# A change to a kernel

A Trainium2 kernel in Tile. Each change is traced through the code before it is run; then its result is given, and at the end why.

## The inputs

From the reference program:

~~~python
kernel_name = 'mk_perceiver_d1_seqx_r2_68bc5c'
~~~

The reference program's inputs, by name, type and shape:

~~~text
x: float32 [8, 64, 512]
ctx_1024: float32 [8, 1601, 512]
L0_xattn_W: float32 [512, 512]
L0_xattn_b: float32 [512]
L0_attn_wq: float32 [512, 1024]
L0_attn_wk: float32 [512, 1024]
L0_attn_wv: float32 [512, 1024]
L0_attn_wo: float32 [1024, 512]
L0_attn_proj: float32 [64, 64]
L0_attn_w1: float32 [512, 2048]
L0_attn_b1: float32 [2048]
L0_attn_w2: float32 [2048, 512]
L0_attn_b2: float32 [512]
L0_attn_g1: float32 [512]
L0_attn_beta1: float32 [512]
L0_attn_g2: float32 [512]
L0_attn_beta2: float32 [512]
L0_ffn_w_router: float32 [512, 8]
L0_ffn_w0: float32 [8, 512, 1024]
L0_ffn_w1: float32 [8, 512, 1024]
L0_ffn_wo: float32 [8, 1024, 512]
~~~

## The kernel

This version passes the check below. Parts that the changes do not touch are left out, as marked.

~~~python
from contextlib import ExitStack
import concourse.bass as bass
import concourse.tile as tile
from concourse import mybir
from concourse.masks import make_identity
from concourse._compat import with_exitstack
F32 = mybir.dt.float32
AF = mybir.ActivationFunctionType
ALU = mybir.AluOpType
AX = mybir.AxisListType
P = 128
B, S, D = 8, 64, 512
LK = 1601
NT = B * S // P
KC = D // P
GK = 512
NG = LK // GK
TAIL = LK - NG * GK
SW = -(-LK // 4)
WIDTHS = [min(SW, LK - SW * g) for g in range(4)]
H, DH = 16, 64
FF = 2048
NE, FE = 8, 1024
NQ = 4
FQ = FE // NQ
R = P // NQ
NI = B * S // P
HELD = 8
NBIG = 7
LN_EPS = 1e-5
RING = 13
AHEAD = 6
# ... lines 33 to 59 left out
):
    nc = tc.nc
    const = ctx.enter_context(tc.tile_pool(name="const", bufs=1))
    resid = ctx.enter_context(tc.tile_pool(name="resid", bufs=1))
    ring = ctx.enter_context(tc.tile_pool(name="ring", bufs=RING))
    tails = ctx.enter_context(tc.tile_pool(name="tails", bufs=4))
    small = ctx.enter_context(tc.tile_pool(name="small", bufs=2))
    banks = ctx.enter_context(ExitStack())
    ps = banks.enter_context(tc.tile_pool(name="ps", bufs=4, space=bass.MemoryType.PSUM))
    dram = ctx.enter_context(tc.tile_pool(name="dram", bufs=1, space=bass.MemoryType.DRAM))
    mn_dram = dram.tile([B * S, D + NE], F32, name="mn_dram")
    def mm_bank(name):
        return ps.tile([P, 512], F32, tag="mm", name=name)
    def acc_bank(name):
        return ps.tile([P, 512], F32, tag="acc", name=name)
    xs = resid.tile([P, NT, D], F32, name="xs")
# ... lines 76 to 79 left out
    def stream(key, src):
        order.append((key, src))
    def stream_transposed(t):
        for g, width in enumerate(WIDTHS):
            for h in range(2):
                src = context_t[2 * t + h, D * SW * g : D * (SW * g + width)]
                stream(("ctxT", t, g, h), src.rearrange("(p c k) -> p c k", p=P, c=KC))
    stream_transposed(0)
    for t in range(NT):
        if t + 1 < NT:
            stream_transposed(t + 1)
        for g in range(NG):
            for h in range(2):
                src = context[2 * t + h, g * GK : (g + 1) * GK, :]
                stream(("ctx", t, g, h), src.rearrange("(p c) d -> p c d", c=GK // P))
        for h in range(2):
            stream(("tail", t, h), context[2 * t + h, NG * GK : LK, :])
    def by_rows(w, r):
        return w[r * 512 : (r + 1) * 512, :].rearrange("(c p) n -> p c n", p=P)
    def by_cols(w, n):
        return w[:, n * 512 : (n + 1) * 512].rearrange("(c p) n -> p c n", p=P)
    for n in range(2):
        stream(("wv", n), by_cols(wv, n))
    for n in range(2):
        stream(("wq", n), by_cols(wq, n))
        stream(("wk", n), by_cols(wk, n))
    for r in range(2):
        stream(("wo", r), by_rows(wo, r))
    for n in range(FF // 512):
        stream(("w1", n), by_cols(w1, n))
        stream(("w2", n), by_rows(w2, n))
    for e in range(NE):
# ... lines 112 to 116 left out
    def issue_to(n):
        while issued[0] < min(n, len(order)):
            key, src = order[issued[0]]
            name = "_".join(str(k) for k in key)
            if key[0] == "tail":
                t_ = tails.tile([P, D], F32, tag="tail", name=name)
                nc.sync.dma_start(t_[:TAIL, :], src)
            elif key[0] == "ctxT":
                t_ = ring.tile([P, 4, WIDTHS[key[2]]], F32, tag="ring", name=name)
                nc.sync.dma_start(t_, src)
            else:
                t_ = ring.tile([P, 4, 512], F32, tag="ring", name=name)
                nc.sync.dma_start(t_, src)
            streamed[key] = t_
            issued[0] += 1
    def need(*key):
        issue_to(place[key] + 1 + AHEAD)
        return streamed[key]
    ident = const.tile([P, P], F32, name="ident")
    make_identity(nc, ident)
    eps = const.tile([P, 1], F32, name="eps")
    nc.gpsimd.memset(eps, LN_EPS)
    xb_bc = const.tile([P, D], F32, name="xb_bc")
    nc.gpsimd.dma_start(xb_bc, xb.partition_broadcast(P))
    b2_bc = const.tile([P, D], F32, name="b2_bc")
    nc.gpsimd.dma_start(b2_bc, b2.partition_broadcast(P))
    def columns(v, n, name):
        c = const.tile([P, n], F32, name=name)
        nc.gpsimd.dma_start(c, v.rearrange("(c p) -> p c", p=P))
        return c
    g1_c = columns(g1, KC, "g1_c")
    beta1_c = columns(beta1, KC, "beta1_c")
    g2_c = columns(g2, KC, "g2_c")
    beta2_c = columns(beta2, KC, "beta2_c")
    b1_c = columns(b1, FF // P, "b1_c")
    router = const.tile([P, KC, NE], F32, name="router")
    nc.gpsimd.dma_start(router, w_router.rearrange("(c p) e -> p c e", p=P))
    proj2 = const.tile([P, P], F32, name="proj2")
    nc.gpsimd.memset(proj2, 0.0)
    for r in range(2):
        nc.gpsimd.dma_start(proj2[r * DH : (r + 1) * DH, r * DH : (r + 1) * DH], proj)
    mask = const.tile([P, P], F32, name="mask")
# ... lines 159 to 169 left out
    enum = const.tile([P, NE], F32, name="enum")
    for e in range(NE):
        nc.gpsimd.memset(enum[:, e : e + 1], float(e - NE))
    ones = const.tile([P, P], F32, name="ones")
    nc.gpsimd.memset(ones, 1.0)
    earlier = const.tile([P, P], F32, name="earlier")
    nc.gpsimd.affine_select(
        out=earlier,
        in_=ones,
        compare_op=ALU.is_gt,
        fill=0.0,
# ... lines 181 to 184 left out
    slot = const.tile([P, P], F32, name="slot")
    nc.gpsimd.iota(
        slot, pattern=[[1, P]], base=1, channel_multiplier=0, allow_small_or_imprecise_dtypes=True
    )
    token = const.tile([P, NT], F32, name="token")
    nc.gpsimd.iota(
        token, pattern=[[P, NT]], base=1, channel_multiplier=1, allow_small_or_imprecise_dtypes=True
    )
    spare = const.tile([P, 1], F32, name="spare")
    nc.gpsimd.iota(
        spare, pattern=[[0, 1]], base=B * S, channel_multiplier=1, allow_small_or_imprecise_dtypes=True
    )
    fold = const.tile([P, R], F32, name="fold")
    nc.gpsimd.tensor_tensor(fold, ident[:, 0:R], ident[:, R : 2 * R], ALU.add)
    for q in range(2, NQ):
        nc.gpsimd.tensor_tensor(fold, fold, ident[:, q * R : (q + 1) * R], ALU.add)
    named = const.tile([P, NT, 2], F32, name="named")
    nc.gpsimd.memset(named, 0.0)
    nc.gpsimd.tensor_copy(named[:, :, 0], token)
    number = const.tile([P, NE, NI - 1], F32, name="number")
    nc.gpsimd.iota(
# ... lines 206 to 208 left out
        channel_multiplier=0,
        allow_small_or_imprecise_dtypes=True,
    )
    which_e = const.tile([P, NE, NI - 1], F32, name="which_e")
    nc.gpsimd.iota(
# ... lines 214 to 216 left out
        channel_multiplier=0,
        allow_small_or_imprecise_dtypes=True,
    )
    turn = [0]
    def evacuate(dst, src):
        turn[0] += 1
        if turn[0] % 2:
            nc.vector.tensor_copy(dst, src)
        else:
            nc.scalar.copy(dst, src)
    def layernorm(dst, src, name):
        mv = small.tile([P, NT, 2], F32, tag="mv", name=f"mv_{name}")
        for t in range(NT):
            st = small.tile([P, 6], F32, tag="st", name=f"st_{name}_{t}")
            nc.vector.bn_stats(st, src[:, t, :])
            nc.vector.bn_aggr(mv[:, t, :], st)
        std = small.tile([P, NT], F32, tag="std", name=f"std_{name}")
        nc.scalar.activation(std, mv[:, :, 1], AF.Sqrt, bias=eps)
        rstd = small.tile([P, NT], F32, tag="rstd", name=f"rstd_{name}")
        nc.vector.reciprocal(rstd, std)
        for t in range(NT):
            nc.vector.tensor_scalar(
                dst[:, t, :], src[:, t, :], mv[:, t, 0:1], rstd[:, t : t + 1], ALU.subtract, ALU.mult
            )
    def transposed(dst, src, name, scale=None, shift=None):
        for c in range(KC):
            bank = mm_bank(f"tr_{name}_{c}")
            for t in range(NT):
                nc.tensor.transpose(bank[:, t * P : (t + 1) * P], src[:, t, c * P : (c + 1) * P], ident)
            if scale is None:
                evacuate(dst[:, c, :], bank)
            else:
                nc.vector.tensor_scalar(
                    dst[:, c, :], bank, scale[:, c : c + 1], shift[:, c : c + 1], ALU.mult, ALU.add
                )
    with (
        tc.tile_pool(name="xa", bufs=1) as xa,
        tc.tile_pool(name="xa2", bufs=2) as xa2,
    ):
        w_sb = xa.tile([P, KC, D], F32, tag="w", name="w_sb")
        nc.sync.dma_start(w_sb, xw.rearrange("(c p) h -> p c h", p=P))
        issue_to(AHEAD)
        pn = xa.tile([P, NT, D], F32, tag="pn", name="pn")
        layernorm(pn, xs, "p")
        pb = xa.tile([P, NT], F32, name="pb")
        for t in range(NT):
            prod = xa2.tile([P, D], F32, tag="tmp", name=f"pb_{t}")
# ... lines 264 to 266 left out
        p_t = xa.tile([P, KC, B * S], F32, tag="pT", name="p_t")
        transposed(p_t, pn, "p")
        pw_t = xa.tile([P, KC, B * S], F32, tag="pn", name="pw_t")
# ... lines 270 to 280 left out
        w_t = xa.tile([P, KC, D], F32, tag="pT", name="w_t")
        nc.sync.dma_start(w_t, xw_t.rearrange("(c p) h -> p c h", p=P))
        def key_group(t, g, scores):
# ... lines 284 to 295 left out
            nc.scalar.activation(
                scores[:, g * SW : g * SW + width], sc[:, :width], AF.Identity, bias=pb[:, t : t + 1]
            )
        def attend(t, scores):
            negmax = small.tile([P, 1], F32, tag="negmax", name=f"negmax_{t}")
            nc.vector.tensor_reduce(negmax, scores, AX.X, ALU.max, negate=True)
            rowsum = small.tile([P, 1], F32, tag="rowsum", name=f"rowsum_{t}")
            nc.scalar.activation(scores, scores, AF.Exp, bias=negmax, accum_out=rowsum)
            rinv = small.tile([P, 1], F32, tag="rinv", name=f"rinv_{t}")
            nc.vector.reciprocal(rinv, rowsum)
            yield
            e_t = xa.tile([P, 4 * NG + 1, P], F32, tag="w", name=f"eT_{t}")
            for g in range(NG + 1):
                bank = mm_bank(f"et_{t}_{g}")
                if g < NG:
                    for j in range(4):
                        k = g * GK + j * P
                        nc.tensor.transpose(bank[:, j * P : (j + 1) * P], scores[:, k : k + P], ident)
                    evacuate(e_t[:, 4 * g : 4 * g + 4, :].rearrange("p j q -> p (j q)"), bank)
                else:
                    nc.tensor.transpose(bank[:TAIL, :P], scores[:, NG * GK : LK], ident)
                    evacuate(e_t[:TAIL, 4 * NG, :], bank[:TAIL, :P])
            av = acc_bank(f"av_{t}")
            for g in range(NG):
                for j in range(4):
                    for h in range(2):
                        nc.tensor.matmul(
                            av[h * S : (h + 1) * S, :],
                            e_t[:, 4 * g + j, h * S : (h + 1) * S],
                            need("ctx", t, g, h)[:, j, :],
                            start=(g == 0 and j == 0),
                            stop=False,
                        )
            for h in range(2):
                nc.tensor.matmul(
                    av[h * S : (h + 1) * S, :],
                    e_t[:TAIL, 4 * NG, h * S : (h + 1) * S],
                    need("tail", t, h)[:TAIL, :],
                    start=False,
                    stop=True,
                )
            av_sb = xa2.tile([P, D], F32, tag="tmp", name=f"av_sb_{t}")
            nc.vector.tensor_scalar(av_sb, av, rinv, None, ALU.mult)
            bank = mm_bank(f"avt_{t}")
            for c in range(KC):
                nc.tensor.transpose(bank[:, c * P : (c + 1) * P], av_sb[:, c * P : (c + 1) * P], ident)
            av_t = xa2.tile([P, KC, P], F32, tag="avT", name=f"avT_{t}")
            evacuate(av_t.rearrange("p c q -> p (c q)"), bank)
            o = acc_bank(f"xo_{t}")
            for c in range(KC):
                nc.tensor.matmul(o, av_t[:, c, :], w_t[:, c, :], start=(c == 0), stop=(c == KC - 1))
            o_sb = xa2.tile([P, D], F32, tag="tmp", name=f"o_sb_{t}")
            nc.vector.tensor_tensor(o_sb, o, xb_bc, ALU.add)
            nc.vector.scalar_tensor_tensor(xs[:, t, :], o_sb, 0.0, xs[:, t, :], ALU.max, ALU.add)
            yield
        attending = None
        for t in range(NT):
            scores = xa2.tile([P, LK], F32, tag="scores", name=f"scores_{t}")
            for g in range(len(WIDTHS)):
                key_group(t, g, scores)
                if g == 0 and attending is not None:
                    next(attending)
            attending = attend(t, scores)
            next(attending)
        next(attending)
    moe = ctx.enter_context(tc.tile_pool(name="moe", bufs=1))
    mid = ctx.enter_context(ExitStack())
    xinp = mid.enter_context(tc.tile_pool(name="xinp", bufs=1))
    xin = xinp.tile([P, NT, D], F32, name="xin")
    with (
        tc.tile_pool(name="la", bufs=1) as la,
        tc.tile_pool(name="la2", bufs=2) as la2,
    ):
        layernorm(xin, xs, "xin")
        hn = la.tile([P, NT, D], F32, tag="aT", name="hn")
        layernorm(hn, xin, "h")
        h_t = la.tile([P, KC, B * S], F32, tag="hT", name="h_t")
        transposed(h_t, hn, "h", g1_c, beta1_c)
        v_sb = la.tile([P, NT, H, DH + 1], F32, tag="v", name="v_sb")
        zero = v_sb[:, NT - 1, :, :].rearrange("p h e -> p (h e)")
        nc.gpsimd.memset(zero[:, :D], 0.0)
        nc.gpsimd.dma_start(out[B * S :, :], zero[:, :D])
        table = dram.tile([P, NE * NI, 2], F32, name="table")
        nc.gpsimd.dma_start(table.rearrange("p k two -> p (k two)"), zero[:, : NE * NI * 2])
        nc.gpsimd.memset(v_sb[:, :, :, DH : DH + 1].rearrange("p t h o -> p (t h o)"), 1.0)
        for n in range(2):
            wv_n = need("wv", n)
            for t in range(NT):
                bank = mm_bank(f"v_{n}_{t}")
                for c in range(KC):
                    nc.tensor.matmul(
# ... lines 387 to 392 left out
                evacuate(
                    v_sb[:, t, n * 8 : (n + 1) * 8, 0:DH], bank.rearrange("p (h e) -> p h e", e=DH)
                )
        a_t = la.tile([P, H * DH // P, B * S], F32, tag="aT", name="a_t")
        def features(j, which):
            w = need(which, j // 4)
            bank = mm_bank(f"{which}_{j}")
            for c in range(KC):
                nc.tensor.matmul(
                    bank,
                    w[:, c, (j % 4) * P : (j % 4 + 1) * P],
                    h_t[:, c, :],
                    start=(c == 0),
                    stop=(c == KC - 1),
                )
            lin = la2.tile([P, B * S], F32, tag="lin", name=f"lin_{which}_{j}")
            nc.scalar.copy(lin, bank)
            pr = acc_bank(f"pr_{which}_{j}")
            nc.tensor.matmul(pr, proj2, lin, start=True, stop=True)
            ex = la2.tile([P, B * S], F32, tag="ex", name=f"ex_{which}_{j}")
            nc.vector.tensor_scalar_min(ex, pr, 0.0)
            nc.scalar.activation(ex, ex, AF.Exp)
            phi = la2.tile([P, B * S], F32, tag=f"phi_{which}", name=f"phi_{which}_{j}")
            nc.vector.scalar_tensor_tensor(phi, pr, 0.0, ex, ALU.max, ALU.add)
            return phi
        def heads(j, q, k):
            at = la2.tile([P, NT, P], F32, tag="at", name=f"at_{j}")
            masked = []
            for r in range(2):
                rows = slice(r * DH, (r + 1) * DH)
                bank = mm_bank(f"qk_{j}_{r}")
                for t in range(NT):
                    cols = slice(t * P, (t + 1) * P)
                    nc.tensor.matmul(bank[:, cols], k[rows, cols], q[rows, cols], start=True, stop=True)
                m = la2.tile([P, NT, P], F32, tag="masked", name=f"masked_{j}_{r}")
                nc.vector.tensor_tensor(
                    m,
                    bank.rearrange("p (t q) -> p t q", t=NT),
                    mask[:, None, :].to_broadcast([P, NT, P]),
                    ALU.mult,
                )
                masked.append(m)
            for r in range(2):
                bank = acc_bank(f"num_{j}_{r}")
                num = bank[:, : NT * (DH + 1)].rearrange("p (t e) -> p t e", t=NT)
                for t in range(NT):
                    nc.tensor.matmul(
                        num[:, t, :], masked[r][:, t, :], v_sb[:, t, 2 * j + r, :], start=True, stop=True
                    )
                den = small.tile([P, NT], F32, tag="den", name=f"den_{j}_{r}")
                nc.vector.tensor_scalar_add(den, num[:, :, DH], 1e-6)
                rden = small.tile([P, NT], F32, tag="rden", name=f"rden_{j}_{r}")
                nc.vector.reciprocal(rden, den)
                nc.vector.tensor_tensor(
                    at[:, :, r * DH : (r + 1) * DH],
                    num[:, :, 0:DH],
                    rden[:, :, None].to_broadcast([P, NT, DH]),
                    ALU.mult,
                )
            bank = mm_bank(f"att_{j}")
            for t in range(NT):
                nc.tensor.transpose(bank[:, t * P : (t + 1) * P], at[:, t, :], ident)
            evacuate(a_t[:, j, :], bank)
        before = None
        for j in range(H // 2):
            qk = (features(j, "wq"), features(j, "wk"))
            if before is not None:
                heads(*before)
            before = (j, *qk)
        heads(*before)
        wo_r = [need("wo", r) for r in range(2)]
        nchunk = H * DH // P
        for t in range(NT):
            o = acc_bank(f"wo_{t}")
            for c in range(nchunk):
                nc.tensor.matmul(
                    o,
                    a_t[:, c, t * P : (t + 1) * P],
                    wo_r[c // 4][:, c % 4, :],
                    start=(c == 0),
                    stop=(c == nchunk - 1),
                )
            nc.vector.tensor_tensor(xin[:, t, :], o, xin[:, t, :], ALU.add)
    mlp = mid.enter_context(tc.tile_pool(name="mlp", bufs=1))
    mlp2 = mid.enter_context(tc.tile_pool(name="mlp2", bufs=2))
    if True:
        h2n = mlp.tile([P, NT, D], F32, tag="mn", name="h2n")
        layernorm(h2n, xin, "h2")
        h2_t = mlp.tile([P, KC, B * S], F32, name="h2_t")
        transposed(h2_t, h2n, "h2", g2_c, beta2_c)
        for t in range(NT):
            nc.gpsimd.tensor_tensor(xin[:, t, :], xin[:, t, :], b2_bc, ALU.add)
            nc.gpsimd.tensor_tensor(xs[:, t, :], xs[:, t, :], xin[:, t, :], ALU.add)
    ordered = {
        mybir.EngineType.PE,
        mybir.EngineType.DVE,
        mybir.EngineType.Activation,
        mybir.EngineType.Pool,
    }
    ctx.enter_context(tc.manual_schedule(engines=ordered))
    acc = [acc_bank(f"mlp_{t}") for t in range(NT)]
    def mlp_out(t, f, hid):
        nc.tensor.matmul(
            acc[t],
            hid[:, t * P : (t + 1) * P],
            need("w2", f // 4)[:, f % 4, :],
            start=(f == 0),
            stop=(f == FF // P - 1),
        )
    hids = []
    nf = FF // P
    for f in range(nf):
        w = need("w1", f // 4)
        bank = mm_bank(f"hid_{f}")
        for c in range(KC):
            nc.tensor.matmul(
                bank,
                w[:, c, (f % 4) * P : (f % 4 + 1) * P],
                h2_t[:, c, :],
                start=(c == 0),
                stop=(c == KC - 1),
            )
        hid = mlp2.tile([P, B * S], F32, tag="hid", bufs=HELD + 1, name=f"hid_sb_{f}")
        nc.scalar.activation(hid, bank, AF.Gelu, bias=b1_c[:, f : f + 1])
        hids.append(hid)
        if 0 < f <= nf - HELD:
            for t in range(NT):
                mlp_out(t, f - 1, hids[f - 1])
    warm = mlp.tile([P, 1], F32, name="warm")
    nc.scalar.activation(warm, eps, AF.Sqrt)
    mn = mlp.tile([P, NT, D + NE], F32, tag="mn", name="mn")
    full = [P, NT, NE]
    rank = moe.tile(full, F32, name="rank")
    spot = moe.tile([P, NT, 2], mybir.dt.uint32, name="spot")
    hot = [moe.tile(full, F32, name=f"hot_{k}") for k in range(2)]
    top = [moe.tile([P, NT], F32, name=f"top_{k}") for k in range(2)]
    first = moe.tile([P, NT, 2], F32, name="first")
    member = moe.tile(full, F32, name="member")
    members = moe.tile(full, F32, name="members")
    def finish(t):
        nc.vector.tensor_tensor(xs[:, t, :], acc[t], xs[:, t, :], ALU.add)
        st = small.tile([P, 6], F32, tag="st", name=f"st_m_{t}")
        nc.vector.bn_stats(st, xs[:, t, :])
        mv = small.tile([P, 2], F32, tag="mv1", name=f"mv_m_{t}")
        nc.vector.bn_aggr(mv, st)
        rstd = small.tile([P, 1], F32, tag="rstd1", name=f"rstd_m_{t}")
        nc.scalar.activation(rstd, mv[:, 1:2], AF.Sqrt, bias=eps)
        nc.vector.reciprocal(rstd, rstd)
        nc.vector.tensor_scalar(
            mn[:, t, :D], xs[:, t, :], mv[:, 0:1], rstd, ALU.subtract, ALU.mult
        )
        nc.scalar.dma_start(mn_dram[t * P : (t + 1) * P, :D], mn[:, t, :D])
        nc.gpsimd.dma_start(out[t * P : (t + 1) * P, :], xs[:, t, :])
    def last_chunks(t, part):
        half = HELD // 2
        for f in range(nf - HELD + part * half, nf - HELD + (part + 1) * half):
            mlp_out(t, f, hids[f])
    m_ts = {}
    def turn_m(t):
        bank = mm_bank(f"tr_m_{t}")
        for c in range(KC):
            nc.tensor.transpose(bank[:, c * P : (c + 1) * P], mn[:, t, c * P : (c + 1) * P], ident)
        m_ts[t] = mlp2.tile([P, KC, P], F32, tag="mT", name=f"m_t_{t}")
        nc.scalar.copy(m_ts[t].rearrange("p c q -> p (c q)"), bank)
    def route(t):
        bank = mm_bank(f"router_{t}")
        for c in range(KC):
            nc.tensor.matmul(
                bank[:, :NE], m_ts[t][:, c, :], router[:, c, :], start=(c == 0), stop=(c == KC - 1)
            )
        logits = small.tile([P, NE], F32, tag="logits", name=f"logits_{t}")
        nc.vector.tensor_copy(logits, bank[:, :NE])
        for k in range(2):
            nc.vector.tensor_reduce(top[k][:, t : t + 1], logits, AX.X, ALU.max)
            which = small.tile([P, NE], F32, tag="which", name=f"which_{t}_{k}")
            nc.vector.scalar_tensor_tensor(
                which, logits, top[k][:, t : t + 1], enum, ALU.is_equal, ALU.mult
            )
            nc.vector.tensor_reduce(first[:, t, k : k + 1], which, AX.X, ALU.min)
            nc.vector.tensor_scalar(
                hot[k][:, t, :], enum, first[:, t, k : k + 1], None, ALU.is_equal
            )
            if k == 0:
                nc.vector.scalar_tensor_tensor(
                    logits, hot[0][:, t, :], -3.0e38, logits, ALU.mult, ALU.add
                )
        nc.vector.tensor_tensor(member[:, t, :], hot[0][:, t, :], hot[1][:, t, :], ALU.add)
        if t == 0:
            nc.vector.tensor_copy(members[:, 0, :], member[:, 0, :])
        else:
            nc.vector.tensor_tensor(members[:, t, :], members[:, t - 1, :], member[:, t, :], ALU.add)
    onehots = {}
    def rank_tile(t):
        bank = mm_bank(f"rank_{t}")
        if t > 0:
            nc.tensor.matmul(bank[:, :NE], ones, members[:, t - 1, :], start=True, stop=False)
        nc.tensor.matmul(bank[:, :NE], earlier, member[:, t, :], start=(t == 0), stop=True)
        nc.vector.scalar_tensor_tensor(
            rank[:, t, :], bank[:, :NE], 1.0, member[:, t, :], ALU.add, ALU.mult
        )
        onehots[t] = mlp2.tile([P, P], F32, tag="onehot", name=f"onehot_{t}")
        nc.vector.tensor_scalar(onehots[t], slot[:, :P], rank[:, t, 0:1], None, ALU.is_equal)
    def first_rows(t):
        for c in range(KC):
            nc.tensor.matmul(
                first_bank[:, c * P : (c + 1) * P],
                mn[:, t, c * P : (c + 1) * P],
                onehots[t],
                start=(t == 0 and c == 0),
                stop=(t == NT - 1),
                skip_group_check=True,
            )
    def tabulate(t):
        r = small.tile([P, 2], F32, tag="r", name=f"r_{t}")
        for k in range(2):
            mine = small.tile([P, NE], F32, tag="which", name=f"mine_{t}_{k}")
# ... lines 609 to 611 left out
        over = small.tile([P, 2], F32, tag="over", name=f"over_{t}")
# ... lines 613 to 615 left out
        at = small.tile([P, 2], F32, tag="at", name=f"at_{t}")
# ... lines 617 to 653 left out
    xg_t0 = moe.tile([P, KC, P], F32, name="xgT_first")
# ... lines 655 to 657 left out
    bank = mm_bank("counts")
    nc.tensor.matmul(bank[:, :NE], ones, members[:, NT - 1, :], start=True, stop=True)
    count = moe.tile([P, NE], F32, name="count")
    nc.vector.tensor_copy(count, bank[:, :NE])
    e2 = moe.tile([P, NT], F32, name="e2")
    nc.vector.tensor_tensor(e2, top[1], top[0], ALU.subtract)
    nc.scalar.activation(e2, e2, AF.Exp)
    r1 = moe.tile([P, NT], F32, name="r1")
# ... lines 666 to 670 left out
    hot2g = moe.tile(full, F32, name="hot2g")
# ... lines 672 to 674 left out
    late = moe.tile([P, NE, NI, 2], F32, name="late")
# ... lines 676 to 680 left out
    pse = ctx.enter_context(tc.tile_pool(name="pse", bufs=1, space=bass.MemoryType.PSUM))
    moe2 = ctx.enter_context(tc.tile_pool(name="moe2", bufs=2))
    if True:
        def side_bank(side, name):
            return pse.tile([P, 512], F32, tag=f"mm{side}", bufs=3 - side, name=name)
        def y_bank(side, name):
            return pse.tile([P, 512], F32, tag=f"y{side}", name=name)
        slots, fetched, turned = {}, {}, {}
        def places(who, n, kind):
            src = moe2.tile([P, n], mybir.dt.uint32, tag=f"src_{kind}", name=f"src_{kind}")
            nc.vector.tensor_scalar(src, who, 1.0, 0.0, ALU.subtract, ALU.max)
            none = moe2.tile([P, n], F32, tag=f"none_{kind}", name=f"none_{kind}")
            nc.vector.tensor_scalar(none, who, 0.0, None, ALU.is_equal)
            dst = moe2.tile([P, n], mybir.dt.uint32, tag=f"dst_{kind}", name=f"dst_{kind}")
            nc.vector.scalar_tensor_tensor(dst, none, spare, src, ALU.mult, ALU.add)
            return src, dst
        def fetch(key, n=P, tag="xg", bufs=4):
            tag = tag if n == P else "xg_part"
            xg = moe2.tile([P, D + NE], F32, tag=tag, bufs=bufs, name=f"xg_{key[0]}_{key[1]}")
# ... lines 700 to 710 left out
        def turn_tile(key, n=P):
            xg = fetched[key]
            name = f"xgt_{key[0]}_{key[1]}"
            bank = (y_bank("w", name) if n == P else side_bank(1, name))
            for c in range(KC):
                nc.tensor.transpose(
                    bank[:, c * n : (c + 1) * n], xg[:n, c * P : (c + 1) * P], ident[:n, :n]
                )
            xg_t = moe2.tile([P, KC, n], F32, tag=f"xgT{n}", name=f"xgT_{key[0]}_{key[1]}")
            evacuate(xg_t.rearrange("p c q -> p (c q)"), bank[:, : KC * n])
            turned[key] = xg_t
        def gated(side, bank, name):
            act = moe2.tile([P, FQ], F32, tag=f"act{side}", name=f"act_{name}")
            nc.scalar.activation(act, bank[:, :FQ], AF.Silu)
            hid = moe2.tile([P, FQ], F32, tag=f"mid{side}", name=f"mid_{name}")
            nc.vector.tensor_tensor(hid, bank[:, FQ:], act, ALU.mult)
            return hid
        def hidden_t(side, hid, name):
            bank = side_bank(side, f"ht_{name}")
            for j in range(2):
                nc.tensor.transpose(bank[:, j * P : (j + 1) * P], hid[:, j * P : (j + 1) * P], ident)
            h_t = moe2.tile([P, 2, P], F32, tag=f"hidT{side}", name=f"hidT_{name}")
            evacuate(h_t.rearrange("p j q -> p (j q)"), bank[:, : 2 * P])
            return h_t
        def add_rows(key, y, n, side):
            _, dst, gate = slots[key]
            y_sb = moe2.tile([P, D], F32, tag=f"ysb{side}", bufs=2 - side, name=f"y_sb_{key[0]}_{key[1]}")
# ... lines 738 to 746 left out
            )
        def whole_tile(key, up_of, down_of, between=lambda k: None):
            nm = f"{key[0]}_{key[1]}"
            xg_t = turned[key]
            def up(q):
                bank = side_bank(0, f"up_{nm}_{q}")
                for c in range(KC):
                    nc.tensor.matmul(
                        bank, xg_t[:, c, :], up_of[q][:, c, :], start=(c == 0), stop=(c == KC - 1)
                    )
                return gated(0, bank, f"{nm}_{q}")
            def down(q, h_t):
                w = down_of[q // 2]
                for j in range(2):
                    nc.tensor.matmul(
                        y, h_t[:, j, :], w[:, 2 * (q % 2) + j, :], start=(q + j == 0), stop=(q + j == NQ)
                    )
# ... lines 764 to 780 left out
        def group(e, up_of, down_of):
# ... lines 782 to 804 left out
            parts = moe2.tile([P, D], F32, tag="parts", bufs=1, name=f"parts_{nm}")
# ... lines 806 to 809 left out
        if True:
            def late_places():
                src, dst = places(late[:, :, :, 0].rearrange("p e i -> p (e i)"), NE * NI, "late")
                for e in range(NE):
                    for i in range(2):
                        k = NI * e + i
                        slots[e, i] = (src[:, k : k + 1], dst[:, k : k + 1])
            few = moe.tile([P, NE], F32, name="few")
            more = moe.tile([P, NE, NI - 1], F32, name="more")
            nc.vector.tensor_scalar(more[:, :, 0], count, float(P + R), None, ALU.is_gt)
            nc.vector.scalar_tensor_tensor(few, count, float(P), more[:, :, 0], ALU.is_gt, ALU.subtract)
            few_i = moe.tile([1, NE], mybir.dt.int32, name="few_i")
            nc.vector.tensor_copy(few_i, few[0:1, :])
            counted = "sums of comparisons of the experts' counts of tokens"
            def load_few():
                _, values = nc.values_load_multi_w_load_instructions(
                    few_i, min_val=0, max_val=1, skip_runtime_bounds_check_because=counted
                )
                return values
            nmore = NE * (NI - 1)
            flat = "p e i -> p (e i)"
            control = moe.tile([1, 1 + 2 * NBIG], mybir.dt.int32, name="control")
            def list_big(k):
                if k == 0:
# ... lines 834 to 836 left out
                    while step < nmore:
                        new = moe.tile([P, nmore], F32, name=f"sums_{step}")
# ... lines 839 to 845 left out
                else:
                    by_big = [P, NBIG, nmore]
                    picked = moe.tile(by_big, F32, name="picked")
# ... lines 849 to 857 left out
                    numbers = moe.tile([P, 2 * NBIG], F32, name="numbers")
                    for v, values in enumerate([number, which_e]):
                        found = moe.tile(by_big, F32, name=f"found_{v}")
# ... lines 861 to 867 left out
                    big_e = moe.tile([P, NBIG], F32, name="big_e")
# ... lines 869 to 891 left out
            def prepare_big(j):
                key = ("big", j)
                pairs = moe2.tile([P, 2], F32, tag=f"pairs_{j > 0}", name=f"pairs_{j}")
# ... lines 895 to 898 left out
                mine = moe2.tile([P, NE], F32, tag=f"mine_{j > 0}", name=f"mine_big_{j}")
                gate = moe2.tile([P, 1], F32, tag=f"gate_{j > 0}", name=f"gate_big_{j}")
# ... lines 901 to 910 left out
            def big_tile(j):
# ... lines 912 to 914 left out
                for q in range(NQ):
                    tiles["up", q] = ring.tile([P, 4, 512], F32, tag="ring", name=f"big_up_{j}_{q}")
                    nc.sync.dma_start(tiles["up", q], e_up[e, q].rearrange("o p c n -> p (o c) n"))
                    if q % 2:
                        n = q // 2
                        tiles["wo", n] = ring.tile([P, 4, 512], F32, tag="ring", name=f"big_wo_{j}_{n}")
# ... lines 921 to 933 left out
            for e in range(NE):
                def between(k, e=e):
                    if e == 0 and k == 0:
                        late_places()
                        for key in [(1, 0), (0, 1), (0, 0), (1, 1), (2, 0), (2, 1)]:
                            fetch(key, R if key[1] else P)
                    if k == (2 if e == 0 else 1) and e + 1 < NE:
                        turn_tile((e + 1, 0))
                    if k == 2:
                        turn_tile((e, 1), R)
                    if e == 1 and k < 2:
                        list_big(k)
                up_of = [need("e_up", e, q) for q in range(NQ)]
                down_of = [need("e_wo", e, n) for n in range(2)]
                whole_tile((e, 0), up_of, down_of, between)
                if e == 0:
                    few_of = load_few()
                if 3 <= e + 2 < NE:
                    for i in range(2):
                        fetch((e + 2, i), R if i else P)
                if e == 3:
                    listed["big"], listed["spots"], listed["experts"] = load_big()
                if e == NE - 2:
                    prepare_big(0)
                with tc.If(few_of[e] > 0):
                    group(e, up_of, down_of)
            def all_big(j):
                with tc.If(listed["big"] > j):
                    big_tile(j)
                    if j + 1 < NBIG:
                        all_big(j + 1)
            all_big(0)
_INS = [
# ... lines 967 to 989 left out
_OUTS = [((B * S + P, D), "float32")]
def kernel(**inputs):
    import numpy as _np
    import concourse.bacc as _bacc
    import concourse.tile as _tile
    from concourse import mybir as _mybir
    from concourse.bass_utils import run_bass_kernel_spmd as _run
    nc = _bacc.Bacc("TRN2", target_bir_lowering=False, num_devices=1)
    order = _np.arange(NG * GK).reshape(NG, P, GK // P).transpose(0, 2, 1).reshape(-1)
    order = _np.concatenate([order, _np.arange(NG * GK, LK)])
    by_key = _np.asarray(inputs["ctx_1024"])[:, order, :]
    parts = []
    for g, width in enumerate(WIDTHS):
        part = by_key[:, SW * g : SW * g + width, :].reshape(B, width, KC, P)
        parts.append(part.transpose(0, 3, 2, 1).reshape(B, -1))
    inputs = dict(inputs)
    inputs["ctx_T"] = _np.concatenate(parts, axis=1)
    up = [
        _np.asarray(inputs[f"L0_ffn_w{i}"]).reshape(NE, KC, P, NQ, FQ).transpose(0, 3, 2, 1, 4)
        for i in range(2)
    ]
    inputs["L0_ffn_up"] = _np.concatenate(up, axis=-1)
    inputs["L0_xattn_W_T"] = _np.asarray(inputs["L0_xattn_W"]).T
    arrays, args = {}, []
    for name in _INS:
        a = _np.ascontiguousarray(inputs[name])
        arrays[f"in_{name}_dram"] = a
        args.append(
            nc.dram_tensor(f"in_{name}_dram", a.shape, _mybir.dt.from_np(a.dtype), kind="ExternalInput").ap()
        )
    for i, (shape, dtype) in enumerate(_OUTS):
        dt = _mybir.dt.from_np(_np.dtype(dtype))
        args.append(nc.dram_tensor(f"out_{i}_dram", shape, dt, kind="ExternalOutput").ap())
    with _tile.TileContext(nc) as tc:
        perceiver_kernel(tc, *args)
    r = _run(nc, [arrays], core_ids=[0])
    return r.results[0]["out_0_dram"][: B * S].reshape(B, S, D)
~~~

## The check

Each version is built for the chip and then run in the instruction-level simulator with its race detector on. The run must end, and the outputs must be finite and agree with the reference within bounds. A version can fail by a data race, a semaphore race, a deadlock, NaN or inf, wrong values, a read of memory that it has not written, or a refusal by the build. The simulator fills memory that was never written with NaN and refuses most reads of bytes that still belong to an earlier tile. Tile gives a tile its slot at its first write; tiles of one tag take their slots in the order in which the code first writes them, while other ready work may be reordered; a deadlock over slots is found when the kernel is built. The race detector takes semaphore waits and drains, with what follows from them, as order. Queue order serves between TensorE's matmuls and transposes, except in the row-tile case below; on another engine it does not order a compute instruction's write after an earlier compute instruction's read, whatever the distance. It also counts as data races, when nothing orders them, two engines on one PSUM bank and 32-partition quadrant, reads included; two matmuls from different row tiles of one tiling mode into one bank and quadrant; and two Pool instructions in which different Q7 cores both read or both write the same 16 partitions, the cores being counted from each operand's start partition. A wait on an engine's compute instruction covers its earlier compute instructions. Most reads of SBUF or PSUM bytes last written under another tensor's name are refused, padding included.

## Change 1, to the kernel above

~~~diff
--- before.py
+++ after.py
@@ -151,10 +151,9 @@
     b1_c = columns(b1, FF // P, "b1_c")
     router = const.tile([P, KC, NE], F32, name="router")
     nc.gpsimd.dma_start(router, w_router.rearrange("(c p) e -> p c e", p=P))
-    proj2 = const.tile([P, P], F32, name="proj2")
-    nc.gpsimd.memset(proj2, 0.0)
+    proj2 = const.tile([P, DH], F32, name="proj2")
     for r in range(2):
-        nc.gpsimd.dma_start(proj2[r * DH : (r + 1) * DH, r * DH : (r + 1) * DH], proj)
+        nc.gpsimd.dma_start(proj2[r * DH : (r + 1) * DH, :], proj)
     mask = const.tile([P, P], F32, name="mask")
     nc.gpsimd.memset(mask, 1.0)
     nc.gpsimd.affine_select(
@@ -362,22 +361,22 @@
     mid = ctx.enter_context(ExitStack())
     xinp = mid.enter_context(tc.tile_pool(name="xinp", bufs=1))
     xin = xinp.tile([P, NT, D], F32, name="xin")
-    with (
-        tc.tile_pool(name="la", bufs=1) as la,
-        tc.tile_pool(name="la2", bufs=2) as la2,
-    ):
+    la = mid.enter_context(tc.tile_pool(name="la", bufs=1))
+    las = ctx.enter_context(ExitStack())
+    la1 = las.enter_context(tc.tile_pool(name="la1", bufs=1))
+    la2 = las.enter_context(tc.tile_pool(name="la2", bufs=2))
+    v_sb = la.tile([P, NT, H * DH], F32, name="v_sb")
+    if True:
         layernorm(xin, xs, "xin")
-        hn = la.tile([P, NT, D], F32, tag="aT", name="hn")
+        hn = v_sb[:, :, :D]
         layernorm(hn, xin, "h")
         h_t = la.tile([P, KC, B * S], F32, tag="hT", name="h_t")
         transposed(h_t, hn, "h", g1_c, beta1_c)
-        v_sb = la.tile([P, NT, H, DH + 1], F32, tag="v", name="v_sb")
-        zero = v_sb[:, NT - 1, :, :].rearrange("p h e -> p (h e)")
+        zero = v_sb[:, NT - 1, :]
         nc.gpsimd.memset(zero[:, :D], 0.0)
         nc.gpsimd.dma_start(out[B * S :, :], zero[:, :D])
         table = dram.tile([P, NE * NI, 2], F32, name="table")
         nc.gpsimd.dma_start(table.rearrange("p k two -> p (k two)"), zero[:, : NE * NI * 2])
-        nc.gpsimd.memset(v_sb[:, :, :, DH : DH + 1].rearrange("p t h o -> p (t h o)"), 1.0)
         for n in range(2):
             wv_n = need("wv", n)
             for t in range(NT):
@@ -390,11 +389,18 @@
                         start=(c == 0),
                         stop=(c == KC - 1),
                     )
-                evacuate(
-                    v_sb[:, t, n * 8 : (n + 1) * 8, 0:DH], bank.rearrange("p (h e) -> p h e", e=DH)
-                )
-        a_t = la.tile([P, H * DH // P, B * S], F32, tag="aT", name="a_t")
-        def features(j, which):
+                evacuate(v_sb[:, t, n * 512 : (n + 1) * 512], bank)
+        ordered = {
+            mybir.EngineType.PE,
+            mybir.EngineType.DVE,
+            mybir.EngineType.Activation,
+            mybir.EngineType.Pool,
+        }
+        ctx.enter_context(tc.manual_schedule(engines=ordered))
+        a_t = la1.tile([P, H * DH // P, B * S], F32, name="a_t")
+        nj = H * DH // P
+        lin, phi, qk_banks, masked, sums = {}, {}, {}, {}, {}
+        def linear(j, which):
             w = need(which, j // 4)
             bank = mm_bank(f"{which}_{j}")
             for c in range(KC):
@@ -405,91 +411,169 @@
                     start=(c == 0),
                     stop=(c == KC - 1),
                 )
-            lin = la2.tile([P, B * S], F32, tag="lin", name=f"lin_{which}_{j}")
-            nc.scalar.copy(lin, bank)
-            pr = acc_bank(f"pr_{which}_{j}")
-            nc.tensor.matmul(pr, proj2, lin, start=True, stop=True)
-            ex = la2.tile([P, B * S], F32, tag="ex", name=f"ex_{which}_{j}")
-            nc.vector.tensor_scalar_min(ex, pr, 0.0)
-            nc.scalar.activation(ex, ex, AF.Exp)
-            phi = la2.tile([P, B * S], F32, tag=f"phi_{which}", name=f"phi_{which}_{j}")
-            nc.vector.scalar_tensor_tensor(phi, pr, 0.0, ex, ALU.max, ALU.add)
-            return phi
-        def heads(j, q, k):
-            at = la2.tile([P, NT, P], F32, tag="at", name=f"at_{j}")
-            masked = []
+            lin[which, j] = la2.tile([P, B * S], F32, tag=f"lin_{which}", name=f"lin_{which}_{j}")
+            nc.scalar.copy(lin[which, j], bank)
+        def features(j):
+            pr = {which: acc_bank(f"pr_{which}_{j}") for which in ("wq", "wk")}
             for r in range(2):
                 rows = slice(r * DH, (r + 1) * DH)
-                bank = mm_bank(f"qk_{j}_{r}")
-                for t in range(NT):
-                    cols = slice(t * P, (t + 1) * P)
-                    nc.tensor.matmul(bank[:, cols], k[rows, cols], q[rows, cols], start=True, stop=True)
-                m = la2.tile([P, NT, P], F32, tag="masked", name=f"masked_{j}_{r}")
+                for which, other in (("wq", r), ("wk", 1 - r)):
+                    nc.tensor.matmul(
+                        pr[which][other * DH : (other + 1) * DH, :],
+                        proj2[rows, :],
+                        lin[which, j][rows, :],
+                        start=True,
+                        stop=True,
+                    )
+            ex = {}
+            for which in pr:
+                ex[which] = la2.tile([P, B * S], F32, tag="ex", name=f"ex_{which}_{j}")
+                nc.vector.tensor_scalar_min(ex[which], pr[which], 0.0)
+                nc.scalar.activation(ex[which], ex[which], AF.Exp)
+            for which in pr:
+                phi[which, j] = la2.tile([P, B * S], F32, tag=f"phi_{which}", bufs=1, name=f"phi_{which}_{j}")
+                nc.vector.scalar_tensor_tensor(phi[which, j], pr[which], 0.0, ex[which], ALU.max, ALU.add)
+        def products(j):
+            banks_ = [mm_bank(f"qk_{j}_{r}") for r in range(2)]
+            for t in range(NT):
+                cols = slice(t * P, (t + 1) * P)
+                for r in range(2):
+                    rows = slice(r * DH, (r + 1) * DH)
+                    nc.tensor.matmul(
+                        banks_[r][:, cols], phi["wk", j][rows, cols], phi["wq", j][rows, cols], start=True, stop=True
+                    )
+            for r in range(2):
+                m = masked[j, r] = la2.tile([P, NT, P], F32, tag="masked", name=f"masked_{j}_{r}")
                 nc.vector.tensor_tensor(
                     m,
-                    bank.rearrange("p (t q) -> p t q", t=NT),
+                    banks_[r].rearrange("p (t q) -> p t q", t=NT),
                     mask[:, None, :].to_broadcast([P, NT, P]),
                     ALU.mult,
                 )
-                masked.append(m)
-            for r in range(2):
-                bank = acc_bank(f"num_{j}_{r}")
-                num = bank[:, : NT * (DH + 1)].rearrange("p (t e) -> p t e", t=NT)
-                for t in range(NT):
+        def attend_j(j):
+            den = acc_bank(f"den_{j}")
+            den_t = den.rearrange("p (t q) -> p t q", t=NT)
+            for s_ in range(2):
+                keys = slice(s_ * S, (s_ + 1) * S)
+                for r in range(2):
                     nc.tensor.matmul(
-                        num[:, t, :], masked[r][:, t, :], v_sb[:, t, 2 * j + r, :], start=True, stop=True
-                    )
-                den = small.tile([P, NT], F32, tag="den", name=f"den_{j}_{r}")
-                nc.vector.tensor_scalar_add(den, num[:, :, DH], 1e-6)
-                rden = small.tile([P, NT], F32, tag="rden", name=f"rden_{j}_{r}")
-                nc.vector.reciprocal(rden, den)
-                nc.vector.tensor_tensor(
-                    at[:, :, r * DH : (r + 1) * DH],
-                    num[:, :, 0:DH],
-                    rden[:, :, None].to_broadcast([P, NT, DH]),
-                    ALU.mult,
-                )
-            bank = mm_bank(f"att_{j}")
+                        den_t[r * DH : (r + 1) * DH, :, keys],
+                        ones[keys, :DH],
+                        masked[j, r][keys, :, keys],
+                        start=True,
+                        stop=True,
+                    )
+            num = acc_bank(f"num_{j}")
             for t in range(NT):
-                nc.tensor.transpose(bank[:, t * P : (t + 1) * P], at[:, t, :], ident)
-            evacuate(a_t[:, j, :], bank)
-        before = None
-        for j in range(H // 2):
-            qk = (features(j, "wq"), features(j, "wk"))
-            if before is not None:
-                heads(*before)
-            before = (j, *qk)
-        heads(*before)
+                for r in range(2):
+                    nc.tensor.matmul(
+                        num[r * DH : (r + 1) * DH, t * P : (t + 1) * P],
+                        v_sb[:, t, (2 * j + r) * DH : (2 * j + r + 1) * DH],
+                        masked[j, r][:, t, :],
+                        start=True,
+                        stop=True,
+                    )
+            rden = la2.tile([P, B * S], F32, tag="rden", bufs=1, name=f"rden_{j}")
+            nc.vector.tensor_scalar_add(rden, den, 1e-6)
+            nc.vector.reciprocal(rden, rden)
+            nc.vector.tensor_tensor(a_t[:, j, :], num, rden, ALU.mult)
+        for j in range(nj):
+            linear(j, "wq")
+            if j > 0:
+                features(j - 1)
+            if j > 1:
+                attend_j(j - 2)
+            linear(j, "wk")
+            if j > 0:
+                products(j - 1)
         wo_r = [need("wo", r) for r in range(2)]
-        nchunk = H * DH // P
-        for t in range(NT):
-            o = acc_bank(f"wo_{t}")
-            for c in range(nchunk):
+        wo_banks = {}
+        def output(t, js):
+            if t not in wo_banks:
+                wo_banks[t] = (mm_bank if t < 2 else acc_bank)(f"wo_{t}")
+            for j in js:
                 nc.tensor.matmul(
-                    o,
-                    a_t[:, c, t * P : (t + 1) * P],
-                    wo_r[c // 4][:, c % 4, :],
-                    start=(c == 0),
-                    stop=(c == nchunk - 1),
-                )
-            nc.vector.tensor_tensor(xin[:, t, :], o, xin[:, t, :], ALU.add)
+                    wo_banks[t],
+                    a_t[:, j, t * P : (t + 1) * P],
+                    wo_r[j // 4][:, j % 4, :],
+                    start=(j == 0),
+                    stop=(j == nj - 1),
+                )
+        attend_j(nj - 2)
+        features(nj - 1)
+        warm2 = small.tile([P, 1], F32, tag="warm2", name="warm2")
+        nc.scalar.activation(warm2, eps, AF.Sqrt)
+        output(0, range(nj - 2))
+        products(nj - 1)
+        output(1, range(nj - 2))
+        attend_j(nj - 1)
+        output(2, range(nj // 2))
+        for t in range(2):
+            output(t, [nj - 2, nj - 1])
+        h2n, h2_t = v_sb[:, :, :D], v_sb[:, :, D:]
+        def join(t):
+            nc.vector.tensor_tensor(xin[:, t, :], wo_banks[t], xin[:, t, :], ALU.add)
+            st = small.tile([P, 6], F32, tag="st", name=f"st_h2_{t}")
+            nc.vector.bn_stats(st, xin[:, t, :])
+            mv = small.tile([P, 2], F32, tag="mv_h2", name=f"mv_h2_{t}")
+            nc.vector.bn_aggr(mv, st)
+            std = small.tile([P, 1], F32, tag="std_h2", name=f"std_h2_{t}")
+            nc.scalar.activation(std, mv[:, 1:2], AF.Sqrt, bias=eps)
+            return mv, std
+        def normal(t, mv, std):
+            rstd = small.tile([P, 1], F32, tag="rstd1", name=f"rstd_h2_{t}")
+            nc.vector.reciprocal(rstd, std)
+            nc.vector.tensor_scalar(h2n[:, t, :], xin[:, t, :], mv[:, 0:1], rstd, ALU.subtract, ALU.mult)
+        def turn_h2(t):
+            bank = mm_bank(f"tr_h2_{t}")
+            for c in range(KC):
+                nc.tensor.transpose(bank[:, c * P : (c + 1) * P], h2n[:, t, c * P : (c + 1) * P], ident)
+            for c in range(KC):
+                dst, part = h2_t[:, c, t * P : (t + 1) * P], bank[:, c * P : (c + 1) * P]
+                if c % 2:
+                    nc.scalar.activation(
+                        dst, part, AF.Identity, scale=g2_c[:, c : c + 1], bias=beta2_c[:, c : c + 1]
+                    )
+                else:
+                    nc.vector.tensor_scalar(
+                        dst, part, g2_c[:, c : c + 1], beta2_c[:, c : c + 1], ALU.mult, ALU.add
+                    )
+        of = join(0), join(1)
+        for t in range(2):
+            normal(t, *of[t])
+        output(2, range(nj // 2, nj))
+        of = join(2)
+        output(3, range(nj // 2))
+        normal(2, *of)
+        turn_h2(0)
+        turn_h2(1)
+        output(3, range(nj // 2, nj))
+        of = join(3)
+        turn_h2(2)
+        normal(3, *of)
+    las.close()
+    nc.scalar.activation(warm2, eps, AF.Gelu)
     mlp = mid.enter_context(tc.tile_pool(name="mlp", bufs=1))
     mlp2 = mid.enter_context(tc.tile_pool(name="mlp2", bufs=2))
-    if True:
-        h2n = mlp.tile([P, NT, D], F32, tag="mn", name="h2n")
-        layernorm(h2n, xin, "h2")
-        h2_t = mlp.tile([P, KC, B * S], F32, name="h2_t")
-        transposed(h2_t, h2n, "h2", g2_c, beta2_c)
-        for t in range(NT):
-            nc.gpsimd.tensor_tensor(xin[:, t, :], xin[:, t, :], b2_bc, ALU.add)
-            nc.gpsimd.tensor_tensor(xs[:, t, :], xs[:, t, :], xin[:, t, :], ALU.add)
-    ordered = {
-        mybir.EngineType.PE,
-        mybir.EngineType.DVE,
-        mybir.EngineType.Activation,
-        mybir.EngineType.Pool,
-    }
-    ctx.enter_context(tc.manual_schedule(engines=ordered))
+    def hidden(f, tokens):
+        w = need("w1", f // 4)
+        if f not in hid_banks:
+            hid_banks[f] = mm_bank(f"hid_{f}")
+        for c in range(KC):
+            nc.tensor.matmul(
+                hid_banks[f][:, tokens],
+                w[:, c, (f % 4) * P : (f % 4 + 1) * P],
+                h2_t[:, c, tokens],
+                start=(c == 0),
+                stop=(c == KC - 1),
+            )
+    hid_banks = {}
+    hidden(0, slice(0, 3 * P))
+    turn_h2(3)
+    hidden(1, slice(0, 3 * P))
+    for t in range(NT):
+        nc.gpsimd.tensor_tensor(xin[:, t, :], xin[:, t, :], b2_bc, ALU.add)
+        nc.gpsimd.tensor_tensor(xs[:, t, :], xs[:, t, :], xin[:, t, :], ALU.add)
     acc = [acc_bank(f"mlp_{t}") for t in range(NT)]
     def mlp_out(t, f, hid):
         nc.tensor.matmul(
@@ -502,18 +586,9 @@
     hids = []
     nf = FF // P
     for f in range(nf):
-        w = need("w1", f // 4)
-        bank = mm_bank(f"hid_{f}")
-        for c in range(KC):
-            nc.tensor.matmul(
-                bank,
-                w[:, c, (f % 4) * P : (f % 4 + 1) * P],
-                h2_t[:, c, :],
-                start=(c == 0),
-                stop=(c == KC - 1),
-            )
+        hidden(f, slice(3 * P, 4 * P) if f < 2 else slice(0, 4 * P))
         hid = mlp2.tile([P, B * S], F32, tag="hid", bufs=HELD + 1, name=f"hid_sb_{f}")
-        nc.scalar.activation(hid, bank, AF.Gelu, bias=b1_c[:, f : f + 1])
+        nc.scalar.activation(hid, hid_banks[f], AF.Gelu, bias=b1_c[:, f : f + 1])
         hids.append(hid)
         if 0 < f <= nf - HELD:
             for t in range(NT):
@@ -1009,6 +1084,8 @@
         for i in range(2)
     ]
     inputs["L0_ffn_up"] = _np.concatenate(up, axis=-1)
+    by_head = _np.asarray(inputs["L0_attn_wk"]).reshape(D, H // 2, 2, DH)
+    inputs["L0_attn_wk"] = by_head[:, :, ::-1, :].reshape(D, H * DH)
     inputs["L0_xattn_W_T"] = _np.asarray(inputs["L0_xattn_W"]).T
     arrays, args = {}, []
     for name in _INS:
~~~

### Trace

**Step 1. The hunks.**
- H1: `proj2` becomes [P, DH], `proj` in both partition halves, memset gone.
- H2: pools `la`, `la1`, `la2` move onto ExitStacks; `v_sb` is [P, 4, 1024]; `hn` aliases `v_sb[:, :, :D]`; the ones column goes.
- H3: V evacuates flat; `manual_schedule` moves earlier; `a_t` in `la1`; `linear` split out.
- H4: new `features`, `products`, `attend_j`, `output`, `join`, `normal`, `turn_h2`, `hidden`; tags `mm` and `acc`, 4 slots each; `h2n`, `h2_t` alias `v_sb`.
- H5: the `w1` loop calls `hidden`.
- H6: the host swaps the head pairs of `wk`.

**Step 2. `hn` in `v_sb`.** `layernorm` writes it, `transposed` reads it, then the `zero` memset, two DMAs and the V evacuations follow. All are under one name, so Tile tracks them. V at n=0,1 covers columns 0:1024 for every t before `attend_j` reads it.

**Step 3. The head swap.** After H6, `lin["wk"]` rows 0:64 hold head 2j+1. At r=0, `other = 1 - r` sends them to `pr["wk"][64:128]`; at r=1 head 2j goes to rows 0:64. So `phi["wk"]` matches `phi["wq"]`. `proj2[rows, :]` is `proj` for both r, written by the two DMAs.

**Step 4. Row tiles in `features`.** Four matmuls, K=64, M=64:
- row 0 → `pr_wq` partitions 0:64
- row 0 → `pr_wk` 64:128
- row 64 → `pr_wq` 64:128
- row 64 → `pr_wk` 0:64

Within one bank the two row tiles write different quadrants, so there is no conflict. In `products`, row tile r writes only `banks_[r]`, and these are two live tiles.

**Step 5. Row tiles in `attend_j`.** `den = acc_bank(f"den_{j}")` is one bank. The operands are `ones[keys, :DH]` and `masked[j, r][keys, :, keys]`, and `keys` starts at partition 0 or 64. The first call is j=0, made at loop trip j=2:
- s_=0, r=0: row tile 0 → partitions 0:64, columns t·128+0:64
- s_=0, r=1: row tile 0 → partitions 64:128, same columns
- s_=1, r=0: row tile 64 → partitions 0:64, columns t·128+64:128
- s_=1, r=1: row tile 64 → partitions 64:128

The first and third write quadrants 0–1 of one bank from different row tiles, all in 64×64 mode. The second and fourth do the same on quadrants 2–3.

Does anything order them? The columns are disjoint, and Tile gives two TensorE instructions queue order only. The four are consecutive TensorE instructions. The third reads `masked[0, 0]` and `ones`, which the first already waited on. Those waits concern other engines, not the completion of the first matmul.

The Trainium skill, "PSUM — Partial Sum Buffer", states that different row tiles cannot access one bank at the same time and that software must synchronise them; the measured result is a collision error or wrong sums. The check denies queue order across row tiles and counts this pair as a race. No printed line separates them. The same pair recurs at j=4 and j=7.

The values themselves are sound: each matmul has `start=True`, clearing bits leaves data, and all 512 columns are written. The denominators sum only the query's own sequence, which equals the full sum if `mask` is block-diagonal. The `mask` lines are left out.

**Step 6. `num`.** K=128, M=64, outputs at partition 0 or 64: these are column tiles with disjoint quadrants. The result is [head dims, tokens], the layout of `a_t[:, j, :]`. `tensor_tensor(a_t, num, rden)` has one PSUM input, which is legal.

**Step 7. `turn_h2`.** One `mm` bank receives four transposes. VectorE then reads c=0,2 and ScalarE reads c=1,3, on all quadrants. That is two engines on one bank. Tile serialises same-bank pairs of two engines within a tensor, and `bank` is one tensor, so the order is c=0, 1, 2, 3 with waits. This comes later than step 5 in any case.

**Step 8. `acc` slots.** `pr` pair j is released after `phi`. The `phi` tag has bufs=1, and its previous holder is read by `products(j-1)`, which is earlier in PE order. Trip 2: `features(1)` takes 2 slots, `attend_j(0)` 2 more, total 4. The tail:
- `attend_j(6)` takes 2, `features(7)` 2, `attend_j(7)` 2 after earlier releases.
- `wo_2` and `wo_3` are freed at `join(2)` and `join(3)`.
- The four `mlp_` tiles are written after that.

No cycle forms.

**Step 9. `mm` slots and `masked`.**
- In the loop, `linear` banks free after the ScalarE copy.
- `products(j-1)` writes `masked[j-1]` into slots read by `attend_j(j-2)`, earlier in the same trip.
- Tail: `wo_0`, two `qk_7` banks and `wo_1` make 4. The `qk` banks free after the mask multiplies; `products(7)` follows `attend_j(6)`.
- `wo_0` and `wo_1` free at the joins, before `turn_h2(0)`.
- `hid_0`, `tr_h2_3` and `hid_1` make 3, possibly with `tr_h2_2` as the fourth.

All fit in four slots.

**Step 10. `lin` slots.** `lin_wq` has bufs=2. `linear(j,"wq")` is live beside j−1, which `features(j-1)` reads next. `ex` holds two tiles in two slots.

**Step 11. `h2n` and `h2_t` over V.** They are written after `attend_j(7)`, the last reader. `h2_t[:, c, tokens]` uses the NT axis as KC, both 4, with 512 columns. `hidden(0, 0:384)` follows `turn_h2(0..2)`; tokens 384:512 are read after `turn_h2(3)`. The second group in `hid_0` starts after the first has stopped, so clearing the bank's bits harms nothing and the data stays. The GpSimd update of `xin` follows `normal(3)`.

**Step 12. Space and pool order.** Per partition, `la` is 16+8 = 24 KiB and now stays live through the MLP. `mlp` loses the 8 KiB `h2_t`, so that phase grows by 16 KiB.
- Known items there, in KiB: ring 104, tails 8, `xs` 8, `xin` 8, `la` 24, `mn` 8.1, `hid` 18, `mT` 4, `onehot` 1, constants about 8. That is about 191, plus `moe` and `small`.
- The `moe` tiles are printed, but their total is not formed here. They are a few KiB, under 208.
- Attention phase: `la1` 16, `la2` 8+4+4+4+2 = 22; the total is about 198 plus `moe`, which is tight.
- `las` closes before `mlp` opens, so the pools stay in stack order.

**Step 13. Ring.** With AHEAD=6, `need("wo", 1)` issues up to six tiles past `wo1`. With `wq1`, `wk1`, `wo0` and `wo1` live, that is 10 of 13 slots.

**Step 14. Weighing.** A refusal for space would come first, but the printed sizes do not show one. Slots close without deadlock and values trace correctly. The `den` matmuls of step 5 put two row tiles into one bank and quadrant with only queue order between them, first at `attend_j(0)`. The forecast is a data race of the PSUM bank-conflict kind.

Verdict before the run: it fails with a data race (chance of passing: 17 in 100).

### Result

The version failed with a data race.

~~~text
PsumBankConflict: PSUM bank conflict (core 0): PE WRITE(den_0_1054) and the earlier PE WRITE(den_0_1054) both use PSUM bank 4, partitions 0-31, and nothing orders them: the earlier instruction is PE instruction #433 and engine PE is only synchronized with PE instructions through #424. PSUM collision: two Tensor Engine matmuls from different row tiles (stationary operands at SBUF partitions 0 and 64, tiling mode 64x64) write the same PSUM bank quadrant (partitions 0-63 and 0-63) without ordering. The PE array runs different row tiles of one tiling mode concurrently; on trn2 this is NRT error 1004 (PSUM_COLLISION) at 4 or more fp32 columns per matmul and silently wrong sums at 1-2 columns.
Prior Instruction I-1055 :  PE Matmult wait:S[DVE_49]>=90 out=[dt.float32@den_0_1054_set:[[512, 64], [128, 4], [1, 64]]] in=[dt.float32@masked_0_0_1027_set:[[512, 64], [128, 4], [1, 64]], dt.float32@ones_120_set:[[128, 64], [1, 64]]] start_tensor_calc=True stop_tensor_calc=True tile_size=(64, 64) tile_position=(0, 0) 
Current Instruction I-1057 :  PE Matmult out=[dt.float32@den_0_1054_set+64:[[512, 64], [128, 4], [1, 64]]] in=[dt.float32@masked_0_0_1027_set+32832:[[512, 64], [128, 4], [1, 64]], dt.float32@ones_120_set+8192:[[128, 64], [1, 64]]] start_tensor_calc=True stop_tensor_calc=True tile_size=(64, 64) tile_position=(64, 0) 
~~~

## Trying a fix

Step 5 already found this fault: instruction I-1057, row tile (64, 0), follows I-1055, row tile (0, 0), into `den_0`, bank 4, partitions 0-63, while PE is synchronized only through #424 and the earlier write is #433. A repair can order them, separate their banks or use one row tile; a full-height contraction over `masked[j, r]` needs no further bank.

~~~diff
--- before.py
+++ after.py
@@ -454,14 +454,12 @@
             den = acc_bank(f"den_{j}")
             den_t = den.rearrange("p (t q) -> p t q", t=NT)
-            for s_ in range(2):
-                keys = slice(s_ * S, (s_ + 1) * S)
-                for r in range(2):
-                    nc.tensor.matmul(
-                        den_t[r * DH : (r + 1) * DH, :, keys],
-                        ones[keys, :DH],
-                        masked[j, r][keys, :, keys],
-                        start=True,
-                        stop=True,
-                    )
+            for r in range(2):
+                nc.tensor.matmul(
+                    den_t[r * DH : (r + 1) * DH, :, :],
+                    ones[:, :DH],
+                    masked[j, r][:, :, :],
+                    start=True,
+                    stop=True,
+                )
             num = acc_bank(f"num_{j}")
             for t in range(NT):
~~~

Each `den` matmul now contracts all 128 partitions, so only one row tile writes the bank, and the two outputs lie in different quadrants. Each fills 512 columns and sums the same keys as `num`, as the old ones column did. Slots and space stay as in the version that built. The other row-tiled writes, in `features` and `products`, stay apart. The risk is a fault in code after `attend_j(0)` that the first stop hid, such as `turn_h2` or the split `hidden` groups. Chance of passing: 85 in 100.

The patched version passed the check.

The pass shows that the slots, space and values hold, and that neither `turn_h2` nor the split `hidden` groups hid a fault that the check reports; the patched version was not run on a chip. The patch cures the fault and adds no wait. It gives up the per-sequence split of the `den` sum and with it the overlap of two row tiles.

## Why change 1 failed

The deciding rule comes from the Trainium skill, "PSUM — Partial Sum Buffer": two matmuls from different row tiles of one tiling mode collide when they write one bank and 32-partition quadrant at the same time, and software must order them. Before the change the denominator came from the ones column of `v_sb`, in a matmul whose operands covered all 128 partitions, so only one row tile wrote that bank. A chip would be harmed too (not run): each `den` matmul writes 4·64 = 256 columns, above the 4 at which error 1004 is raised.

The trace in hindsight. Step 5 decided it, naming the first and third `den` matmuls of `attend_j(0)`. Its "recurs at j=4 and j=7" is too short a list: the code issues the same pair in every `attend_j` call, j=0 to 7. The sums recount: 191 and 198 KiB in step 12, 10 of 13 ring slots in step 13.

Step 5's "The values themselves are sound" rested on the left-out `mask` lines, and the run of the failing version stopped before it compared values. The patched version sums all 128 keys and does not need that premise. Step 12 did not form the total of the `moe` tiles; the build succeeded, which settles space and slot deadlock. The patched version keeps `features`, `products` and `turn_h2` unchanged and passes, so steps 4 and 7 hold for the check.

To carry over. When a change slices matmul operands so that they start at different partitions (K of 64 at 0 and 64), list each matmul's row tile against its output bank and quadrant. Two matmuls from different row tiles of one tiling mode that write one bank and quadrant need an order that queue order does not give, even with disjoint columns.
